# A change to a kernel

A Trainium2 kernel in raw Bass. Each change is traced through the code before it is run; then its result is given, and at the end why.

## The inputs

The reference program's inputs, by name, type and shape:

~~~text
x: float32 [128, 64, 128]
ctx_1024: float32 [128, 64, 128]
mask_SxS2_ik0: int32 [64, 64]
g_xattn: float32 [2]
g_ffn: float32 [2]
L0_xattn_wq: float32 [128, 128]
L0_xattn_bq: float32 [128]
L0_xattn_wk: float32 [128, 128]
L0_xattn_bk: float32 [128]
L0_xattn_wv: float32 [128, 128]
L0_xattn_bv: float32 [128]
L0_xattn_wo: float32 [128, 128]
L0_xattn_bo: float32 [128]
L0_xattn_time_decay: float32 []
L0_ffn_router_ln_scale: float32 [128]
L0_ffn_router_ln_bias: float32 [128]
L0_ffn_router_w: float32 [8, 128]
L0_ffn_router_b: float32 [8]
L0_ffn_expert_ln_scale: float32 [8, 128]
L0_ffn_expert_ln_bias: float32 [8, 128]
L0_ffn_w1: float32 [8, 512, 128]
L0_ffn_b1: float32 [8, 512]
L0_ffn_w2: float32 [8, 128, 512]
L0_ffn_b2: float32 [8, 128]
L1_xattn_w_q: float32 [128, 1024]
L1_xattn_w_k: float32 [128, 1024]
L1_xattn_w_v: float32 [128, 1024]
L1_xattn_out_w: float32 [128, 1024]
L1_xattn_out_b: float32 [128]
L1_ffn_w1: float32 [512, 128]
L1_ffn_conv_w: float32 [512, 1, 3]
L1_ffn_conv_b: float32 [512]
L1_ffn_w2: float32 [128, 512]
~~~

## The kernel

This version passes the check below. Parts that the changes do not touch are left out, as marked.

~~~python
from contextlib import ExitStack
import numpy as np
import concourse.bass as bass
import concourse.mybir as mybir
F32 = mybir.dt.float32
BF16 = mybir.dt.bfloat16
F16 = mybir.dt.float16
I32 = mybir.dt.int32
U32 = mybir.dt.uint32
ALU = mybir.AluOpType
ACT = mybir.ActivationFunctionType
AX = mybir.AxisListType
P = 128
B, S, D = 128, 64, 128
T = B * S
NT = T // P
H = 16
HP = H // 2
DK0 = D // H
DK1 = 64
E, F = 8, 512
FM = F // P
G4 = 4
NG = NT // G4
# ... lines 25 to 38 left out
EXW = 2 * F + D + FM + 2
ROUND = 1.5 * 2.0 ** 23
LOW16 = 26112.0
def wait(eng, sem, value):
    if isinstance(value, int) and value <= 0:
        return
    eng.wait_ge(sem, value)
# ... lines 46 to 51 left out
def build(nc, a, out):
    keep = ExitStack()
    with keep:
# ... lines 55 to 57 left out
        ident = kept("ident", [P, P])
# ... lines 59 to 61 left out
        ffn = {"W1": kept("F_W1", [P, F]), "W2": kept("F_W2", [P, FM, D], BF16), "taps": kept("F_taps", [P, FM, 3]),
               "bias": kept("F_bias", [P, FM]), "scale": kept("F_scale", [P, 2]), "W3": kept("F_W3", [P, 3, F]), "W1b": kept("F_W1b", [P, F], BF16)}
        att = {"WQ": kept("L1WQ", [P, H * DK1]), "WK": kept("L1WK", [P, H * DK1]), "WV": kept("L1WV", [P, H * DK1]),
               "WO": kept("L1WO", [P, HP, D]), "bias": kept("L1bias", [P, S]), "bo": kept("L1bo", [P, D])}
        xs = nc.dram_tensor("rows_in", (SLOTS, D), F32, kind="Internal").ap()
        ys = nc.dram_tensor("rows_out", (SLOTS, D), F32, kind="Internal").ap()
        early = {"yr": kept("yr", [P, EARLY, 2, D]), "x1": kept("x1", [P, 2, D]), "stats": kept("stats1", [P, NT, 6]),
                 "mean": kept("mean1", [P, NT]), "rstd": kept("rstd1", [P, NT]), "nv": [kept(f"nv{i}", [P, NT]) for i in range(3)],
                 "yg": kept("yg", [P, 2, GE, D]), "out": [keep.enter_context(nc.semaphore(f"y_out{u}")) for u in range(2)],
                 "cx": kept("cx", [P, 4, P]), "ctx_in": [keep.enter_context(nc.semaphore(f"ctx_in{u}")) for u in range(4)],
                 "in": [keep.enter_context(nc.semaphore(f"early_in{t}")) for t in range(EARLY)]}
        passed = keep.enter_context(nc.semaphore("passed"))
        with ExitStack() as ctx:
# ... lines 75 to 78 left out
            prep = {"mask": held("maski", [P, S], I32), "W2": held("W2f", [P, FM, D])}
            layer0(nc, a, X, ident, gate, weight, slot, owner, row_group, att, ffn, prep, xs, ys)
            expert_groups(nc, a, ident, gate, owner, row_group, xs, ys, passed, att, ffn, prep, X, weight, slot, early)
        attention_ffn(nc, a, X, ident, gate, att, ffn, weight, slot, ys, early, out)
def layer0(nc, a, X, ident, gate, weight, slot, owner, row_group, att, ffn, prep, xs, ys):
    with ExitStack() as ctx:
# ... lines 85 to 88 left out
        def ps(name, shape):
            return ctx.enter_context(nc.psum_tensor(f"L0{name}", shape, F32))
        scale = float(np.float32(1.0 / np.sqrt(DK0)))
# ... lines 92 to 102 left out
        bias, decay = sb("bias", [P, S]), sb("decay", [P, 1])
        rln, rw, rbias, rank = sb("rln", [P, 2]), sb("rw", [P, 2, E]), sb("rbias", [P, E]), sb("rank", [P, E])
        lnb = sb("lnb", [P, P])
        group_no, before = sb("group_no", [P, NGR]), sb("before", [P, P])
        ones, part = sb("ones", [P, P]), sb("part", [P, P])
        zero = sb("zero", [P, G4 * D])
# ... lines 109 to 117 left out
        sc = sb("sc", [P, 4, H, S])
# ... lines 119 to 142 left out
        W = [sb(f"W{i}", [P, HP, P]) for i in range(3)]
        WT = [att["WK"], att["WQ"], att["WV"]]
        psS = ps("psS", [P, H, S])
        psP = ps("psP", [P, HP, P])
        psX = ps("psX", [P, 4, P])
        psQ = ps("psQ", [P, 4, P])
        psO = ps("psO", [P, 512])
        psR = ps("psR", [P, 512])
        raw_at, rank_at, count_at, out_at = 0, 128, 192, 256
        set_at = out_at
        s = {n: sem(n) for n in [
            "const_in", "route_in", "w_in", "f_in", "gates_done", "masked", "filled", "zeroed", "zero_out", "clear_out", "set_ps", "set_out", "made",
            "norm1_step", "stats_one", "xn_ready", "turn_ps", "turned_out", "qkv_ps", "qkv_ready", "half_ps", "scores_ps", "scores_out",
# ... lines 156 to 161 left out
        LX, LQ, LS, LE, LT, LV, LO, LU, LL = 1, 2, 3, 4, 5, 6, 8, 9, 10
# ... lines 163 to 168 left out
        def turns_of(k):
            return [(j, k - lag) for j, lag in ((0, LX), (1, LV + 1), (2, LU)) if 0 <= k - lag < NT]
# ... lines 171 to 187 left out
        L0_LOADS = [(ident, "ident"), (wk, "wkT0"), (wq, "wqT0"), (wv, "wvT0"), (gate, "gates"), (wo, "woT0"), (bv, "bv0"),
# ... lines 189 to 193 left out
        def _(sp):
# ... lines 195 to 221 left out
            sp.dma_start(xs.rearrange("(g p i) d -> p g (i d)", p=P, i=G4),
                         zero[:].unsqueeze(1).broadcast_to([P, SLOTS // (G4 * P), G4 * D])).then_inc(s["zero_out"], 16)
            sp.dma_start(ys.rearrange("(g p i) d -> p g (i d)", p=P, i=G4),
                         zero[:].unsqueeze(1).broadcast_to([P, SLOTS // (G4 * P), G4 * D])).then_inc(s["clear_out"], 16)
# ... lines 226 to 230 left out
        def _(pe):
            mm = nc.tensor.matmul
            def turn(k):
# ... lines 234 to 236 left out
                for j, t in turns_of(k):
# ... lines 238 to 246 left out
                    last = nc.tensor.transpose(psX[:, j, :], src, ident[:])
                last.then_inc(s["turn_ps"], 1)
            def project_qkv(t):
# ... lines 250 to 259 left out
                mm(psQ[:, 0, :], wq[:], turned[:, (t + LX) % 2, 0, :], start=True, stop=True).then_inc(s["qkv_ps"], 1)
            def score(t, g):
                r = slice(32 * g, 32 * g + 32)
                for b in range(2):
                    q = slice(64 * b, 64 * b + 64)
                    last = mm(psS[q, 4 * g:4 * g + 4, :], QT[r, t % 2, q], KT[r, t % 2, :, q], start=True, stop=True)
                return last
            def scores_even(t):
                wait(pe, s["scores_out"], t)
# ... lines 269 to 275 left out
            def turn_probs(t):
                wait(pe, s["exp_ready"], t + 1)
                wait(pe, s["PT_ready"], t)
                for j in range(HP):
                    last = nc.tensor.transpose(psP[:, j, :], sc[:, t % 4, 2 * j:2 * j + 2, :].rearrange("q h k -> q (h k)"),
                                               ident[:])
# ... lines 282 to 290 left out
            def route(k):
# ... lines 292 to 295 left out
                if 0 <= t < NT:
                    wait(pe, s["turned_out"], t + LV + 1 + 1 - LX)
# ... lines 298 to 300 left out
                if 0 <= t < NT:
                    wait(pe, s["turned_out"], t + LU + 1 - LX)
# ... lines 303 to 316 left out
            def turn_weight(n):
# ... lines 318 to 320 left out
                for i in range(4):
                    c = 4 * (n % 2) + i
                    last = nc.tensor.transpose(psP[:, c, :], W[n // 2][:, c, :], ident[:])
                last.then_inc(s["prod_ps"], 1)
            def set_out_bias():
                nc.tensor.transpose(psR[:, set_at:set_at + P], bv[:], ident[:]).then_inc(s["set_ps"], 1)
# ... lines 327 to 363 left out
        def _(act):
            def take_turned(k):
# ... lines 366 to 370 left out
                wait(act, s["qkv_ps"], min(k - 2 - LX + 1, NT))
                if k - 2 >= LV + 1:
                    wait(act, s["route_ps"], route_jobs(k - 2 + LL - LU if k - 2 >= LU else k - 2 + LO - LV - 1))
                nc.scalar.activation(turned[:, k % 2, lo:hi, :], psX[:, lo:hi, :], ACT.Copy).then_inc(s["turned_out"], 1)
            def take_qkv(t):
# ... lines 376 to 379 left out
                for i in range(4):
                    nc.scalar.activation(KT[:, t % 2, i, :], psQ[:, 1, :], ACT.Identity, bias=bkm[:, i:i + 1],
                                         scale=one_of_4[:, i:i + 1])
                for p in range(2):
                    r = slice(64 * p, 64 * p + 64)
                    last = nc.scalar.activation(V[r, t % 6, :, :, DK0 * p:DK0 * p + DK0],
                                                psQ[r, 2, :].rearrange("k (b j d) -> k b j d", b=2, d=DK0), ACT.Copy)
                last.then_inc(s["qkv_ready"], 1)
            def exps(t):
                wait(act, s["shifted"], t + 1)
                nc.scalar.activation(sc[:, t % 4, :, :], sc[:, t % 4, :, :], ACT.Exp, scale=scale).then_inc(s["exp_ready"], 1)
            def take_probs(t):
                wait(act, s["PT_ps"], t + 1)
                wait(act, s["pv_ps"], t - 1)
                nc.scalar.activation(PT[:, t % 2, :, :], psP[:], ACT.Copy).then_inc(s["PT_ready"], 1)
            def take_weight(n):
                act.wait_ge(s["prod_ps"], n + 1)
                c = 4 * (n % 2)
                nc.scalar.activation(WT[n // 2][:, c * P:(c + 4) * P], psP[:, c:c + 4, :].rearrange("f j h -> f (j h)"),
                                     ACT.Copy).then_inc(s["prod_out"], 1)
# ... lines 400 to 405 left out
            for k in range(STEPS):
# ... lines 407 to 409 left out
                if 0 <= k - LT < NT:
                    take_probs(k - LT)
                if 0 <= k - LE < NT:
                    exps(k - LE)
# ... lines 414 to 418 left out
        def _(dve):
# ... lines 420 to 422 left out
            def wide(v, n):
                return v.unsqueeze(2).broadcast_to([P, n, E])
# ... lines 425 to 461 left out
            def layernorm(t):
                wait(dve, s["norm1_step"], norm1_done[chunk(t)])
                wait(dve, s["turn_ps"], t - 1)
                vec.tensor_scalar(xn[:, t % 2, :], X[:, t, :], mean[:, t:t + 1], rstd[:, t:t + 1], ALU.subtract,
                                  ALU.mult).then_inc(s["xn_ready"], 1)
            def add_bias(t):
                wait(dve, s["scores_ps"], t + 1)
                wait(dve, s["PT_ps"], t - 3)
                vec.tensor_tensor(sc[:, t % 4, :, :], psS[:], bias[:].unsqueeze(1).broadcast_to([P, H, S]),
                                  ALU.add).then_inc(s["scores_out"], 1)
            def tops(t):
                dve.wait_ge(s["scores_out"], t + 1)
# ... lines 474 to 479 left out
            def divide(t):
# ... lines 481 to 484 left out
                by = rden[:, t % 2, :].rearrange("q (j p) -> q j p", p=2).unsqueeze(3).broadcast_to([P, HP, 2, DK0])
# ... lines 486 to 490 left out
            def new_stats(t):
                dve.wait_ge(s["x_new"], t + 1)
                vec.bn_stats(stats2[:, t, :], X[:, t, :]).then_inc(s["x_stats"], 1)
            def route(r, i):
# ... lines 495 to 499 left out
                ranks = rank[:].unsqueeze(1).broadcast_to([P, n, E])
# ... lines 501 to 540 left out
                elif i == 19:
                    dve.wait_ge(s["raw_taken"], r + 1)
                    ins = vec.scalar_tensor_tensor(lg, lg, 1.0, rbias[:].unsqueeze(1).broadcast_to([P, n, E]), ALU.mult, ALU.add)
# ... lines 544 to 614 left out
            def set_masks():
                dve.wait_ge(s["const_in"], 16 * len(L0_LOADS))
                vec.tensor_scalar(bias[:], bias[:], decay[:, 0:1], -1.0 / scale, ALU.mult, ALU.mult).then_inc(s["made"], 1)
# ... lines 618 to 627 left out
            def set_router():
# ... lines 629 to 631 left out
                vec.tensor_copy(lnb[:], rln[:, 1:2].broadcast_to([P, P])).then_inc(s["made"], 1)
# ... lines 633 to 642 left out
            def set_table():
# ... lines 644 to 652 left out
                for h in range(2):
                    vec.tensor_scalar(coef[:, h, :], group_no[:, 0:E], expert[:, h:h + 1], None, ALU.is_lt)
                    vec.tensor_scalar(same[:, h, :], group_no[:, 0:E], expert[:, h:h + 1], -1000.0, ALU.is_equal, ALU.mult)
                    vec.tensor_copy(values4[:, h, :], pair[:, h:h + 1].broadcast_to([P, P]))
                    ins = vec.tensor_copy(values4[:, 2 + h, :], expert[:, h:h + 1].broadcast_to([P, P]))
# ... lines 658 to 665 left out
            for k in range(STEPS):
                if 0 <= k - LS < NT:
                    add_bias(k - LS)
                if 0 <= k < NT:
                    layernorm(k)
# ... lines 671 to 679 left out
                if 0 <= k - LO < NT:
                    add_x(k - LO)
                    new_stats(k - LO)
# ... lines 683 to 703 left out
            vec.tensor_tensor(chosen8[:], coef[:], more[:].unsqueeze(1).broadcast_to([P, 2, E]), ALU.mult)
# ... lines 705 to 718 left out
            link(vec.tensor_tensor(from9[:], group_no[:, 0:NSING].unsqueeze(2).broadcast_to([P, NSING, E + 1]),
                                   start9[:].unsqueeze(1).broadcast_to([P, NSING, E + 1]), ALU.is_ge))
            link(vec.tensor_reduce(owner_s[:], from9[:, :, 1:E + 1], AX.X, ALU.add))
            link(vec.tensor_tensor(from9[:], from9[:], move9[:].unsqueeze(1).broadcast_to([P, NSING, E + 1]), ALU.mult))
# ... lines 723 to 735 left out
        def _(pool):
            def shift(t):
                pool.wait_ge(s["top_ready"], t + 1)
                nc.gpsimd.tensor_tensor(sc[:, t % 4, :, :], sc[:, t % 4, :, :], top[:, t % 2, :].unsqueeze(2).broadcast_to([P, H, S]),
# ... lines 740 to 772 left out
def expert_groups(nc, a, ident, gate, owner, row_group, xs, ys, passed, att, ffn, prep, X, weight, slot, early):
    with ExitStack() as ctx:
# ... lines 775 to 778 left out
        W = GE * P
# ... lines 780 to 791 left out
        o2, ob2, ob1, oln = F, 2 * F, 2 * F + D, 2 * F + D + FM
# ... lines 793 to 795 left out
        W1, W2q, taps, wmean, W3 = ffn["W1"], ffn["W2"], ffn["taps"], ffn["scale"], ffn["W3"]
# ... lines 797 to 824 left out
        def _(pe):
            mm = nc.tensor.matmul
            def turn(t, u, w):
                wait(pe, x_in[w], 2 * (t - w) + 16)
                wait(pe, s["xT_ready"], t)
                for i in range(blocks(t)):
                    last = nc.tensor.transpose(psX[:, i * P:(i + 1) * P], xg[:, w, i, :], ident[:])
# ... lines 832 to 870 left out
        def _(dve):
# ... lines 872 to 877 left out
            def take_y(t, u, w):
# ... lines 879 to 881 left out
                nc.vector.tensor_tensor(yg[:, u, 0:n, :], psY[:, u, 0:n, :],
                                        wx[:, w, ob2:ob2 + D].unsqueeze(1).broadcast_to([P, n, D]),
# ... lines 884 to 890 left out
            def prepare(t, u, w):
                if not isinstance(t, int):
                    return
                scale = float(np.float32(1.0 / np.sqrt(DK1)))
# ... lines 895 to 898 left out
                elif t == 1:
                    vec.tensor_scalar(bias[:], maski[:], 0.0, -1e9 / scale, ALU.is_equal, ALU.mult)
                    vec.tensor_scalar(bo[:], bo[:], gate[:, 2:3], None, ALU.mult)
                    vec.tensor_scalar(WO[:], WO[:], gate[:, 2:3], None, ALU.mult)
                elif t == 2:
                    dve.wait_ge(sum_ps, 1)
                    link(vec.tensor_scalar(wmean[:], psw[:, 0:2], 1.0 / (F * D), 1e-5, ALU.mult, ALU.max))
# ... lines 906 to 916 left out
                elif t == 5:
                    for j in range(3):
                        for m in range(FM):
                            n[0] += 1
                            vec.tensor_scalar(diag[:, j, m, :], ident[:], taps[:, m, j:j + 1], None, ALU.mult).then_inc(prep_step, 1)
# ... lines 922 to 926 left out
            def collect(t, u, w):
                i = early_tile(t)
                if i is None:
                    return
                dve.wait_ge(early_in[i], 32)
                link(vec.scalar_tensor_tensor(x1[:, i % 2, :], yr[:, i, 0, :], weight[:, i, 0:1], X[:, i, :], ALU.mult, ALU.add))
                link(vec.scalar_tensor_tensor(X[:, i, :], yr[:, i, 1, :], weight[:, i, 1:2], x1[:, i % 2, :], ALU.mult, ALU.add))
                link(vec.bn_stats(stats1[:, i, :], X[:, i, :]))
# ... lines 935 to 951 left out
            stepped(NGR, [(0, take_x), (3, collect), (2, take_y), (3, early_norm), (1, prepare)])
        @block.gpsimd
        def _(pool):
# ... lines 955 to 962 left out
            def fetch(t, u, w):
                i = early_tile(t)
                if i is None:
                    return
                if i == 0:
                    for v in range(2):
                        pool.wait_ge(y_out[v], 16 * ((EARLY_AT - 3 - v) // 2))
                for k in range(2):
                    nc.gpsimd.indirect_dma_start(yr[:, i, k, :], None, ys,
                                                 bass.IndirectOffsetOnAxis(ap=slot[:, i, k:k + 1].bitcast(U32), axis=0)
                                                 ).then_inc(early_in[i], 16)
            stepped(NGR, [(0, fetch), (0, store)])
def attention_ffn(nc, a, X, ident, gate, att, ffn, weight, slot, ys, early, out):
    with ExitStack() as ctx:
# ... lines 977 to 980 left out
        def ps(name, shape):
            return ctx.enter_context(nc.psum_tensor(f"L1{name}", shape, F32))
        scale = float(np.float32(1.0 / np.sqrt(DK1)))
        WQ, WK, WV, WO, bias, bo = att["WQ"], att["WK"], att["WV"], att["WO"], att["bias"], att["bo"]
        W1, W2q, taps, cb, wmean, W3 = ffn["W1b"], ffn["W2"], ffn["taps"], ffn["bias"], ffn["scale"], ffn["W3"]
        W = G4 * P
# ... lines 987 to 993 left out
        sc = sb("sc", [P, SR, H, S])
# ... lines 995 to 1000 left out
        xd = sb("xd", [P, 2, G4, D])
        xq = sb("xq", [P, 2, G4, D])
        xqT = sb("xqT", [P, 2, W])
        xi = sb("xi", [P, 2, G4, D], BF16)
        xiT = sb("xiT", [P, 2, W], BF16)
        step = sb("step", [P, 2, W])
        identb, identh = sb("identb", [P, P], BF16), sb("identh", [P, P], F16)
        am, inv, scl, mul = (sb(n, [P, NT]) for n in ("am", "inv", "scl", "mul"))
# ... lines 1009 to 1014 left out
        psS = ps("psS", [P, 2, HP, S])
        psY = ps("psY", [P, 2, 512])
        psT = ps("psT", [P, 2, 4, P])
        psM = ps("psM", [P, 4, P])
        psF = ps("psF", [P, 512])
        s = {n: sem(n) for n in [
            "consts", "x_one", "x_mid", "x_mid_stats", "norm1_step", "xn_ready", "xnT_ps", "xnT_ready", "k_ps", "k_ready", "q_ps", "q_ready",
            "v_ps", "v_ready", "scores_ps", "scores_out", "top_ready", "shifted", "exp_ready", "den_ready", "rden_ready",
            "probs_ready", "PT_ps", "PT_ready", "pv_ps", "OT_ready", "out_ps", "bo_added", "x_new", "x_stats",
            "norm2_step", "xq_ready", "x_ps", "xqT_ready", "steps_ps", "steps_ready", "h_ps", "h_scaled", "c_act", "c_1", "conv", "th_ready", "hs_ready",
# ... lines 1025 to 1028 left out
        collects = {}
        for t in range(EARLY, NT):
            collects.setdefault(max(1 + (t - EARLY) // 2, t - 13), []).append(t)
        fetches = {k - 1: ts for k, ts in collects.items()}
        LN, LX, LV, LT, LO = 0, 1, 2, 3, 4
        FN, FX, FH, FT, FB = 7, 10, 11, 16, 17
        LAST = NT + LT
        FIRST_DIRECT = NT - 2 * G4
        INT_GROUPS = FIRST_DIRECT // G4
        UNITS = range(LAST - FB, NT)
        DIRECT_AT = {50: [56], 51: [57], 52: [58], 53: [59], 55: [60], 56: [61], 57: [62], 58: [63]}
        XQ_AT = 53
        NORM_OPS, FFN_OPS = 17, 25
        def chunk(t):
            return next(c for c, (lo, hi) in enumerate(NORMS) if lo <= t < hi)
        def flat(ps):
# ... lines 1045 to 1051 stand in the diff
                return f"S{t % 2}", flat(psS[:, t % 2, :, :])
            if stage == "turn":
                return f"T{t % 2}", flat(psT[:, t % 2, :, :])
            if stage == "back":
                return f"Y{t % 2}", psY[:, t % 2, :]
            return "M", psM[:, 2, :]
        def halves(ps, dt):
            v = (flat(ps) if len(ps.shape) == 3 else ps).bitcast(dt)
            return v[:, 0:W]
        def tile(k, lag):
            return k - lag if 0 <= k - lag < NT else None
# ... lines 1063 to 1079 left out
        def _(pe):
            mm = nc.tensor.matmul
            freed = {"M": None, "F": None, "T0": (s["OT_ready"], 2 * NT), "T1": (s["OT_ready"], 2 * NT),
                     "Y0": (s["v_ready"], 2 * NT), "Y1": (s["v_ready"], 2 * NT), "S0": (s["scores_out"], NT), "S1": (s["scores_out"], NT)}
            def take_bank(bank, sem, value):
                if freed[bank]:
                    pe.wait_ge(*freed[bank])
                freed[bank] = (sem, value)
            def turn_x(t):
                pe.wait_ge(s["xn_ready"], t + 1)
                take_bank("M", s["xnT_ready"], t + 1)
                nc.tensor.transpose(psM[:, 0, :], xn[:, t % 2, :], ident[:]).then_inc(s["xnT_ps"], 1)
# ... lines 1092 to 1099 left out
            def project_q(t, c):
                pe.wait_ge(s["xnT_ready"], t + 1)
                pe.wait_ge(s["k_ready"], 2 * t + c + 1)
                for i in range(4):
                    j = 4 * c + i
                    last = mm(psY[:, c, i * P:(i + 1) * P], WQ[:, j * P:(j + 1) * P], xnT[:, t % 2, :], start=True, stop=True)
                last.then_inc(s["q_ps"], 1)
            def project_v(t, b):
                pe.wait_ge(s["q_ready"], min(2 * (t + 1) + b + 1, 2 * NT))
                for p in range(2):
                    rhs = WV[:].rearrange("f (j p d) -> f p j d", p=2, d=DK1)[:, p, :, :]
                    last = mm(psY[64 * p:64 * p + 64, b, :], cx[:, t % CR, 64 * b:64 * b + 64], rhs, start=True, stop=True)
                last.then_inc(s["v_ps"], 1)
# ... lines 1113 to 1118 stand in the diff
                        for b in range(2):
                            q = slice(64 * b, 64 * b + 64)
                            last = mm(psS[q, p, j, :], QT[r, t % 2, j, q], KT[r, t % 2, j, q], start=True, stop=True)
                last.then_inc(s["scores_ps"], 1)
            def turn_probs(t, c):
                if c == 0:
                    pe.wait_ge(s["probs_ready"], t + 1)
                wait(pe, s["OT_ready"], 2 * (t - 1) + c + 1)
                for i in range(4):
                    j = 4 * c + i
                    last = nc.tensor.transpose(psT[:, c, i, :], sc[:, t % SR, 2 * j:2 * j + 2, :].rearrange("q h k -> q (h k)"),
                                               ident[:])
                last.then_inc(s["PT_ps"], 1)
            def values(t):
                pe.wait_ge(s["v_ready"], 2 * t + 2)
                pe.wait_ge(s["PT_ready"], 2 * t + 2)
                for i in range(HP // 2):
                    for b in range(2):
                        q = slice(64 * b, 64 * b + 64)
                        for e in range(2):
                            for p in range(2):
                                r = slice(64 * p, 64 * p + 64)
                                last = mm(psT[64 * e:64 * e + 64, p, i, q], V[r, t % 2, b, 2 * i + e, :],
# ... lines 1142 to 1168 stand in the diff
                pe.wait_ge(s["xqT_ready"], g + 1)
                name, ps = bank("hidden", n)
                take_bank(name, s["conv"], n + 1)
                mm(ps, W1[:, m * P:(m + 1) * P], xiT[:, g % 2, :], start=True, stop=True).then_inc(s["h_ps"], 1)
            def hidden_and_conv(n):
                g, m = n // FM, n % FM
                pe.wait_ge(s["xqT_ready"], g + 1)
                name, ps = bank("hidden", n)
                take_bank(name, s["hs_ready"], n + 1)
                of = slice(m * P, (m + 1) * P)
                x, h = (v.rearrange("f (b i) -> f b i", i=S) for v in (xqT[:, g % 2, :], ps))
                mm(ps, W3[:, 1, of], xqT[:, g % 2, :], start=True, stop=False)
                mm(h[:, :, 1:S], W3[:, 0, of], x[:, :, 0:S - 1], start=False, stop=False)
                mm(h[:, :, 0:S - 1], W3[:, 2, of], x[:, :, 1:S], start=False, stop=True).then_inc(s["h_ps"], 1)
            def turn_h(t):
                g, i = t // G4, t % G4
                pe.wait_ge(s["hs_ready"], FM * (g + 1))
                name, ps = bank("turn", t)
                take_bank(name, s["z_out"], t + 1)
                for m in range(FM):
                    last = nc.tensor.transpose(ps[:, m * P:(m + 1) * P], hs[:, g % 2, m, i * P:(i + 1) * P], ident[:])
                last.then_inc(s["t_ps"], 1)
            def turn_back(t):
                pe.wait_ge(s["z_out"], t + 1)
                name, ps = bank("back", t)
                take_bank(name, s["q_out"], t + 1)
                ps = halves(ps, F16)
                for m in range(FM):
                    low = z[:, t % 2, m, :].bitcast(F16).rearrange("q (f h) -> q f h", h=2)[:, :, 0]
                    last = nc.tensor.transpose(ps[:, m * P:(m + 1) * P], low, identh[:])
                last.then_inc(s["b_ps"], 1)
            def project(t):
                pe.wait_ge(s["q_out"], t + 1)
                name, ps = bank("project", t)
                take_bank(name, s["x_fin"], t + 1)
                for m in range(FM):
                    last = mm(ps[:, 0:D], qT[:, t % 2, m, :], W2q[:, m, :], start=(m == 0), stop=(m == FM - 1))
                last.then_inc(s["o_ps"], 1)
            pe.wait_ge(s["consts"], 1)
            for k in range(LAST):
                tx, tv, tt = tile(k, LX), tile(k, LV), tile(k, LT)
                n, th, tb = tile(k, FH), tile(k, FT), tile(k, FB)
                if tx is not None:
                    project_k(tx, 0)
                if tt is not None:
                    turn_probs(tt, 0)
                if tx is not None:
                    turn_x(tx)
                if tt is not None:
                    turn_probs(tt, 1)
                if tx is not None:
                    project_k(tx, 1)
                if n is not None:
# ... lines 1222 to 1246 stand in the diff
                if t + 1 < NT:
                    turn_h(t + 1)
                for n in DIRECT_AT.get(t, []):
                    hidden_and_conv(n)
                turn_back(t)
                if t > UNITS[0]:
                    project(t - 1)
                if t == XQ_AT:
                    turn_xq(NG - 1)
            project(NT - 1)
        @block.scalar
        def _(act):
            def take_xnT(t):
                act.wait_ge(s["xnT_ps"], t + 1)
                wait(act, s["q_ps"], 2 * (t - 2) + 2)
                nc.scalar.activation(xnT[:, t % 2, :], psM[:, 0, :], ACT.Copy).then_inc(s["xnT_ready"], 1)
            def take_k(t, c):
                act.wait_ge(s["k_ps"], 2 * t + c + 1)
                wait(act, s["scores_ps"], t - 1)
                nc.scalar.activation(KT[:, t % 2, 4 * c:4 * c + 4, :], psY[:, c, :].rearrange("f (j k) -> f j k", j=4),
                                     ACT.Copy).then_inc(s["k_ready"], 1)
            def take_q(t, c):
                act.wait_ge(s["q_ps"], 2 * t + c + 1)
                nc.scalar.activation(QT[:, t % 2, 4 * c:4 * c + 4, :], psY[:, c, :].rearrange("f (j k) -> f j k", j=4),
                                     ACT.Copy).then_inc(s["q_ready"], 1)
            def take_v(t, b):
                act.wait_ge(s["v_ps"], 2 * t + b + 1)
                wait(act, s["pv_ps"], t - 1)
                nc.scalar.activation(V[:, t % 2, b, :, :], psY[:, b, :].rearrange("k (j d) -> k j d", j=HP),
                                     ACT.Copy).then_inc(s["v_ready"], 1)
            def exps(t):
                act.wait_ge(s["shifted"], t + 1)
                nc.scalar.activation(sc[:, t % SR, :, :], sc[:, t % SR, :, :], ACT.Exp, scale=scale).then_inc(s["exp_ready"], 1)
            def take_probs(t, c):
                act.wait_ge(s["PT_ps"], 2 * t + c + 1)
                wait(act, s["pv_ps"], t - 1)
                nc.scalar.activation(PT[:, t % 2, 4 * c:4 * c + 4, :], psT[:, c, :, :], ACT.Copy).then_inc(s["PT_ready"], 1)
            def take_o(t, c):
                act.wait_ge(s["pv_ps"], t + 1)
                wait(act, s["out_ps"], t - 1)
                nc.scalar.activation(OT[:, t % 2, 4 * c:4 * c + 4, :], psT[:, c, :, :], ACT.Copy).then_inc(s["OT_ready"], 1)
            def take_xqT(g):
                act.wait_ge(s["x_ps"], g + 1)
                wait(act, s["h_ps"], FM * (g - 1))
                ps = bank("xq", G4 * g)[1]
                if g < INT_GROUPS:
                    nc.scalar.activation(xiT[:, g % 2, :], halves(ps, BF16), ACT.Copy).then_inc(s["xqT_ready"], 1)
                else:
                    nc.scalar.activation(xqT[:, g % 2, :], ps, ACT.Copy).then_inc(s["xqT_ready"], 1)
# ... lines 1296 to 1302 stand in the diff
                wait(act, s["hs_ready"], n - FM + 1)
                nc.scalar.activation(hc[:, m, :], bank("hidden", n)[1], ACT.Identity, bias=cb[:, m:m + 1],
                                     scale=taps[:, m, 1:2]).then_inc(s["c_act"], 1)
            def tanh(n):
                g, m = n // FM, n % FM
                act.wait_ge(s["conv"], n + 1)
                wait(act, s["t_ps"], G4 * (g - 1))
                nc.scalar.activation(hs[:, g % 2, m, :], hc[:, m, :], ACT.Tanh, scale=0.5).then_inc(s["th_ready"], 1)
            def silu(n):
                g, m = n // FM, n % FM
                act.wait_ge(s["h_ps"], n + 1)
                wait(act, s["t_ps"], G4 * (g - 1))
                nc.scalar.activation(hs[:, g % 2, m, :], bank("hidden", n)[1], ACT.Silu, bias=cb[:, m:m + 1]).then_inc(s["hs_ready"], 1)
            def rounding(t):
                act.wait_ge(s["scl_ready"], t + 1)
                wait(act, s["b_ps"], t - 1)
                nc.scalar.activation(z[:, t % 2, :, :].rearrange("q m f -> q (m f)"), bank("turn", t)[1], ACT.Identity, bias=nround[:, 0:1],
                                     scale=scl2[:, t:t + 1]).then_inc(s["z_out"], 1)
            def take_z(t):
                act.wait_ge(s["b_ps"], t + 1)
                wait(act, s["o_ps"], t - 1)
                nc.scalar.activation(qT[:, t % 2, :, :].rearrange("f m q -> f (m q)"), halves(bank("back", t)[1], F16), ACT.Identity,
                                     bias=nround[:, 1:2]).then_inc(s["q_out"], 1)
            act.wait_ge(s["consts"], 1)
# ... lines 1327 to 1360 stand in the diff
                if k >= FX and (k - FX) % G4 == 0 and k - FX < NT:
                    take_xqT((k - FX) // G4)
                    if (k - FX) // G4 < INT_GROUPS:
                        take_steps((k - FX) // G4)
            rounding(LAST - 1 - FT)
            tanh(FIRST_DIRECT - 1)
            for t in UNITS:
                if t + 1 < NT:
                    rounding(t + 1)
                for n in DIRECT_AT.get(t, []):
                    silu(n)
                take_z(t)
                if t == XQ_AT:
                    take_xqT(NG - 1)
        @block.vector
        def _(dve):
            vec = nc.vector
            steps1, steps2 = [0], [0]
            done1, done2 = [0] * len(NORMS), [0] * NG
            def wide(v, n):
                return v.unsqueeze(2).broadcast_to([P, n, D])
            def collect(t):
                dve.wait_ge(rows_in[t % YR], 32 * (t // YR) + 32)
                vec.scalar_tensor_tensor(x1[:, t % 2, :], yr[:, t % YR, 0, :], weight[:, t, 0:1], X[:, t, :], ALU.mult,
                                         ALU.add).then_inc(s["x_one"], 1)
                dve.wait_ge(s["x_one"], t - EARLY + 1)
                vec.scalar_tensor_tensor(X[:, t, :], yr[:, t % YR, 1, :], weight[:, t, 1:2], x1[:, t % 2, :], ALU.mult,
                                         ALU.add).then_inc(s["x_mid"], 1)
                dve.wait_ge(s["x_mid"], t - EARLY + 1)
                vec.bn_stats(stats1[:, t, :], X[:, t, :]).then_inc(s["x_mid_stats"], 1)
# ... lines 1391 to 1422 left out
            def ffn_in(g, i):
                at = slice(G4 * g, G4 * g + G4)
                x = xd[:, g % 2, :, :]
                if i == 0:
                    dve.wait_ge(s["x_stats"], G4 * g + G4)
# ... lines 1428 to 1431 left out
                elif i == 17:
                    for j in range(G4):
                        t = G4 * g + j
# ... lines 1435 to 1439 left out
                elif i == 20:
                    ins = vec.tensor_scalar(inv[:, at], am[:, at], 1e-5, 1.0 / 127.0, ALU.max, ALU.mult)
                elif i == 21:
                    ins = vec.reciprocal(scl[:, at], inv[:, at])
                elif i == 22:
                    ins = vec.tensor_tensor(mul[:, at], scl[:, at], rstd2[:, at], ALU.mult)
                elif i == 23:
                    for j in range(G4):
                        t = G4 * g + j
                        ins = vec.tensor_scalar(xd[:, g % 2, j, :], xd[:, g % 2, j, :], mul[:, t:t + 1], ROUND, ALU.mult, ALU.add)
                else:
                    wait(dve, s["x_ps"], g - 1)
                    if g < INT_GROUPS:
                        vec.tensor_scalar(xi[:, g % 2, :, :], x, ROUND, None, ALU.subtract).then_inc(s["xq_ready"], 1)
                        return
                    vec.scalar_tensor_tensor(xq[:, g % 2, :, :], x, ROUND, wide(inv[:, at], G4), ALU.subtract,
# ... lines 1456 to 1460 left out
            def small(k, j):
                for c, (lo, hi) in enumerate(NORMS):
                    if c > 0 and lo - 3 <= k < lo:
                        jobs = range(6 * (k - lo + 3), min(6 * (k - lo + 3) + 6, NORM_OPS))
                    else:
                        continue
                    for i in jobs:
                        if (i - jobs[0]) * 5 // len(jobs) == j:
                            norm1(c, i)
                for g in range(NG):
                    first = 9 * (k - (G4 * g + FN))
                    for i in range(max(first, 0), min(first + 9, FFN_OPS)):
                        if (i - first) * 5 // 9 == j:
                            ffn_in(g, i)
            def layernorm(t):
                wait(dve, s["norm1_step"], done1[chunk(t)])
                wait(dve, s["xnT_ps"], t - 1)
                vec.tensor_scalar(xn[:, t % 2, :], X[:, t, :], mean1[:, t:t + 1], rstd1[:, t:t + 1], ALU.subtract,
                                  ALU.mult).then_inc(s["xn_ready"], 1)
            def add_bias(t):
                dve.wait_ge(s["scores_ps"], t + 1)
                wait(dve, s["PT_ps"], 2 * (t - SR) + 2)
                vec.tensor_tensor(sc[:, t % SR, :, :].rearrange("q (j p) k -> q p j k", p=2), psS[:],
                                  bias[:].unsqueeze(1).unsqueeze(1).broadcast_to([P, 2, HP, S]),
                                  ALU.add).then_inc(s["scores_out"], 1)
            def tops(t):
                dve.wait_ge(s["scores_out"], t + 1)
# ... lines 1488 to 1496 left out
            def add_x(t):
                dve.wait_ge(s["out_ps"], t + 1)
                dve.wait_ge(s["bo_added"], t + 1)
                vec.tensor_tensor(X[:, t, :], psM[:, 1, :], X[:, t, :], ALU.add).then_inc(s["x_new"], 1)
            def new_stats(t):
                dve.wait_ge(s["x_new"], t + 1)
                vec.bn_stats(stats2[:, t, :], X[:, t, :]).then_inc(s["x_stats"], 1)
            def scale(n):
                g = n // FM
                dve.wait_ge(s["h_ps"], n + 1)
                dve.wait_ge(s["steps_ready"], g + 1)
                h = bank("hidden", n)[1]
                vec.tensor_tensor(h, h, step[:, g % 2, :], ALU.mult).then_inc(s["h_scaled"], 1)
            def conv_left(n):
                m = n % FM
                dve.wait_ge(s["c_act"], n + 1)
                h = bank("hidden", n)[1].rearrange("f (b i) -> f b i", i=S)
                c = hc[:, m, :].rearrange("f (b i) -> f b i", i=S)
                vec.scalar_tensor_tensor(c[:, :, 1:S], h[:, :, 0:S - 1], taps[:, m, 0:1], c[:, :, 1:S], ALU.mult,
                                         ALU.add).then_inc(s["c_1"], 1)
            def conv_right(n):
                m = n % FM
                dve.wait_ge(s["c_1"], n + 1)
                h = bank("hidden", n)[1].rearrange("f (b i) -> f b i", i=S)
                c = hc[:, m, :].rearrange("f (b i) -> f b i", i=S)
                vec.scalar_tensor_tensor(c[:, :, 0:S - 1], h[:, :, 1:S], taps[:, m, 2:3], c[:, :, 0:S - 1], ALU.mult,
# ... lines 1523 to 1528 left out
            def largest(t):
                dve.wait_ge(s["t_ps"], t + 1)
                vec.tensor_reduce(am2[:, t:t + 1], bank("turn", t)[1], AX.X, ALU.max, apply_absolute_value=True).then_inc(s["am_done"], 1)
# ... lines 1532 to 1539 left out
            def residual(t):
                dve.wait_ge(s["inv_ready"], t + 1)
                dve.wait_ge(s["o_ps"], t + 1)
                vec.scalar_tensor_tensor(X[:, t, :], bank("project", t)[1][:, 0:D], inv2[:, t:t + 1], X[:, t, :], ALU.mult,
                                         ALU.add).then_inc(s["x_fin"], 1)
            vec.memset(nround[:, 0:1], ROUND + LOW16)
            vec.memset(nround[:, 1:2], -1536.0)
            vec.tensor_scalar(identb[:], ident[:], 1.0, None, ALU.mult)
            vec.tensor_scalar(identh[:], ident[:], 1.0, None, ALU.mult).then_inc(s["consts"], 1)
# ... lines 1549 to 1580 stand in the diff
                    largest(th)
                    scales(th)
            LAST_NORM = {50: range(11, 18), 51: range(18, 23), 52: range(23, FFN_OPS)}
            new_stats(NT - 1)
            for i in range(6):
                ffn_in(NG - 1, i)
            twice_silu(FIRST_DIRECT - 1)
            for i in range(6, 11):
                ffn_in(NG - 1, i)
            for t in UNITS:
# ... lines 1591 to 1593 left out
                for i in LAST_NORM.get(t, []):
                    ffn_in(NG - 1, i)
                if t > UNITS[0]:
                    residual(t - 1)
            residual(NT - 1)
        @block.gpsimd
        def _(pool):
            def broad(v):
                return v.unsqueeze(2).broadcast_to([P, H, S])
# ... lines 1603 to 1612 left out
                nc.gpsimd.tensor_tensor(X[:, t, :], X[:, t, :], bo[:], ALU.add).then_inc(s["bo_added"], 1)
            def fetch(t):
                wait(pool, s["x_mid"], t - YR + 1 - EARLY)
                for k in range(2):
                    nc.gpsimd.indirect_dma_start(yr[:, t % YR, k, :], None, ys,
                                                 bass.IndirectOffsetOnAxis(ap=slot[:, t, k:k + 1].bitcast(U32), axis=0)
                                                 ).then_inc(rows_in[t % YR], 16)
            for u in range(2):
# ... lines 1621 to 1634 stand in the diff
                    shift(tx)
def kernel(x, ctx_1024, mask_SxS2_ik0, g_xattn, g_ffn, L0_xattn_wq, L0_xattn_bq, L0_xattn_wk, L0_xattn_bk, L0_xattn_wv,
           L0_xattn_bv, L0_xattn_wo, L0_xattn_bo, L0_xattn_time_decay, L0_ffn_router_ln_scale, L0_ffn_router_ln_bias,
           L0_ffn_router_w, L0_ffn_router_b, L0_ffn_expert_ln_scale, L0_ffn_expert_ln_bias, L0_ffn_w1, L0_ffn_b1,
           L0_ffn_w2, L0_ffn_b2, L1_xattn_w_q, L1_xattn_w_k, L1_xattn_w_v, L1_xattn_out_w, L1_xattn_out_b, L1_ffn_w1,
           L1_ffn_conv_w, L1_ffn_conv_b, L1_ffn_w2):
    import concourse.bacc as bacc
    from concourse.bass_utils import run_bass_kernel_spmd
    n = np.asarray
    def rows(v):
        return np.broadcast_to(n(v).reshape(1, -1), (P, n(v).size))
    pos = np.arange(P)
    g = np.stack([n(g_xattn)[0], n(g_ffn)[0], n(g_xattn)[1], n(g_ffn)[1]])
    ins = {
        "x": n(x).reshape(T, D), "ctxT": n(ctx_1024).reshape(T, D).T, "gates": rows(g),
        "ident": np.eye(P, dtype=np.float32),
        "one_of_4": (pos[:, None] // DK0 % 4 == np.arange(4)[None, :]).astype(np.float32),
        "distance": np.abs(pos[:, None] % S - np.arange(S)[None, :]).astype(np.float32),
# ... lines 1653 to 1659 left out
        "experts": np.concatenate([
            n(L0_ffn_w1).transpose(0, 2, 1), n(L0_ffn_w2).reshape(E, D, FM, P).transpose(0, 3, 2, 1).reshape(E, P, F),
            np.broadcast_to(n(L0_ffn_b2)[:, None, :], (E, P, D)), n(L0_ffn_b1).reshape(E, FM, P).transpose(0, 2, 1),
# ... lines 1663 to 1679 left out
    return r.results[0]["out_0"].reshape(B, S, D)
~~~

## The check

Each version is built for the chip and then run in the instruction-level simulator with its race detector on. The run must end, and the outputs must be finite and agree with the reference within bounds. A version can fail by a data race, a semaphore race, a deadlock, NaN or inf, wrong values, a read of memory that it has not written, or a refusal by the build. The simulator fills memory that was never written with NaN and refuses most reads of bytes that still belong to an earlier tile. The race detector takes semaphore waits and drains, with what follows from them, as order. Queue order serves between TensorE's matmuls and transposes, except in the row-tile case below; on another engine it does not order a compute instruction's write after an earlier compute instruction's read, whatever the distance. It also counts as data races, when nothing orders them, two engines on one PSUM bank and 32-partition quadrant, reads included; two matmuls from different row tiles of one tiling mode into one bank and quadrant; and two Pool instructions in which different Q7 cores both read or both write the same 16 partitions, the cores being counted from each operand's start partition. A wait on an engine's compute instruction covers its earlier compute instructions. Most reads of SBUF or PSUM bytes last written under another tensor's name are refused, padding included.

## Change 1, to the kernel above

~~~diff
--- before.py
+++ after.py
@@ -1045,7 +1045,9 @@
             return ps.rearrange("p i f -> p (i f)")
         def bank(stage, t):
             if stage == "xq":
-                return ("M", psM[:, 2:4, :]) if t // G4 < INT_GROUPS else ("F", psF[:, :])
+                return ("S", flat(psS[:, 0, :, :])) if t // G4 < INT_GROUPS else ("F", psF[:, :])
+            if stage == "steps":
+                return "S", flat(psS[:, 1, :, :])
             if t + {"hidden": FH, "turn": FT, "back": FB, "project": FB}[stage] < LAST:
                 return ("M", psM[:, 2:4, :]) if stage == "back" else ("F", psF[:, :])
             if stage == "hidden":
@@ -1113,6 +1115,9 @@
             def scores(t):
                 pe.wait_ge(s["q_ready"], 2 * t + 2)
                 wait(pe, s["scores_out"], t)
+                g = min((t + LX - FX - 1) // G4 + 1, INT_GROUPS)
+                wait(pe, s["xqT_ready"], g)
+                wait(pe, s["steps_ready"], g)
                 for j in range(HP):
                     for p in range(2):
                         r = slice(64 * p, 64 * p + 64)
@@ -1142,27 +1147,30 @@
                                           PT[r, t % 2, 2 * i + e, q], start=True, stop=True)
                 last.then_inc(s["pv_ps"], 1)
             def project_out(t):
-                pe.wait_ge(s["OT_ready"], 2 * t + 2)
                 take_bank("M", s["x_new"], t + 1)
                 for i in range(HP):
+                    if i % 4 == 0:
+                        pe.wait_ge(s["OT_ready"], 2 * t + i // 4 + 1)
                     last = mm(psM[:, 1, :], OT[:, t % 2, i, :], WO[:, i, :], start=(i == 0), stop=(i == HP - 1))
                 last.then_inc(s["out_ps"], 1)
             def turn_xq(g):
                 pe.wait_ge(s["xq_ready"], g + 1)
                 name, ps = bank("xq", G4 * g)
-                take_bank(name, s["xqT_ready"], g + 1)
                 if g < INT_GROUPS:
+                    pe.wait_ge(s["scores_out"], min(G4 * g + FX - LX + 1, NT))
                     ps = halves(ps, BF16)
+                else:
+                    take_bank(name, s["xqT_ready"], g + 1)
                 x, eye = (xi, identb) if g < INT_GROUPS else (xq, ident)
                 for i in range(G4):
                     last = nc.tensor.transpose(ps[:, i * P:(i + 1) * P], x[:, g % 2, i, :], eye[:])
                 last.then_inc(s["x_ps"], 1)
             def turn_steps(g):
                 pe.wait_ge(s["xq_ready"], g + 1)
-                take_bank("F", s["steps_ready"], g + 1)
+                ps = bank("steps", G4 * g)[1]
                 for i in range(G4):
                     t = G4 * g + i
-                    last = nc.tensor.transpose(psF[:, i * P:(i + 1) * P], inv[:, t:t + 1].broadcast_to([P, P]), ident[:])
+                    last = nc.tensor.transpose(ps[:, i * P:(i + 1) * P], inv[:, t:t + 1].broadcast_to([P, P]), ident[:])
                 last.then_inc(s["steps_ps"], 1)
             def hidden(n):
                 g, m = n // FM, n % FM
@@ -1222,25 +1230,26 @@
                     hidden(n)
                 if tx is not None:
                     project_q(tx, 0)
+                if tb is not None:
+                    turn_back(tb)
+                if tx is not None:
+                    project_q(tx, 1)
                 if tt is not None:
                     values(tt)
                 if tx is not None:
-                    project_q(tx, 1)
-                if tb is not None:
-                    turn_back(tb)
+                    scores(tx)
                 if tv is not None:
                     project_v(tv, 0)
                     project_v(tv, 1)
-                if tx is not None:
-                    scores(tx)
                 if tb is not None:
                     project(tb)
-                if k >= FX and (k - FX) % G4 == 0 and k - FX < NT:
+                if k >= FX and (k - FX) % G4 == 0 and INT_GROUPS <= (k - FX) // G4 < NG:
                     turn_xq((k - FX) // G4)
-                if k >= FX and (k - FX) % G4 == 0 and (k - FX) // G4 < INT_GROUPS:
-                    turn_steps((k - FX) // G4)
                 if tt is not None:
                     project_out(tt)
+                if k >= FX and (k - FX) % G4 == 0 and (k - FX) // G4 < INT_GROUPS:
+                    turn_xq((k - FX) // G4)
+                    turn_steps((k - FX) // G4)
                 if th is not None:
                     turn_h(th)
             for t in UNITS:
@@ -1296,7 +1305,7 @@
             def take_steps(g):
                 act.wait_ge(s["steps_ps"], g + 1)
                 wait(act, s["h_scaled"], FM * (g - 1))
-                nc.scalar.activation(step[:, g % 2, :], psF[:, :], ACT.Copy).then_inc(s["steps_ready"], 1)
+                nc.scalar.activation(step[:, g % 2, :], bank("steps", G4 * g)[1], ACT.Copy).then_inc(s["steps_ready"], 1)
             def centre(n):
                 m = n % FM
                 act.wait_ge(s["h_scaled"], n + 1)
@@ -1327,34 +1336,32 @@
             for k in range(LAST):
                 tx, tv, tt = tile(k, LX), tile(k, LV), tile(k, LT)
                 n, n2, th, tb = tile(k, FH), tile(k, FH + 1), tile(k, FT), tile(k, FB)
+                if tv is not None:
+                    exps(tv)
                 if tx is not None:
                     take_k(tx, 0)
-                if tt is not None:
-                    take_probs(tt, 0)
                 if tile(k - 1, FT) is not None:
                     rounding(tile(k - 1, FT))
                 if tx is not None:
                     take_xnT(tx)
                 if tt is not None:
+                    take_probs(tt, 0)
                     take_probs(tt, 1)
                 if tx is not None:
                     take_k(tx, 1)
-                if tv is not None:
-                    exps(tv)
                 if n is not None:
                     centre(n)
                 if tx is not None:
                     take_q(tx, 0)
+                if n2 is not None:
+                    tanh(n2)
+                if tx is not None:
+                    take_q(tx, 1)
+                if tb is not None:
+                    take_z(tb)
                 if tt is not None:
                     take_o(tt, 0)
-                if tx is not None:
-                    take_q(tx, 1)
-                if tt is not None:
                     take_o(tt, 1)
-                if n2 is not None:
-                    tanh(n2)
-                if tb is not None:
-                    take_z(tb)
                 if tv is not None:
                     take_v(tv, 0)
                     take_v(tv, 1)
@@ -1549,32 +1556,32 @@
             for k in range(LAST):
                 tx, tv, tt, to = tile(k, LX), tile(k, LV), tile(k, LT), tile(k, LO)
                 n, n2, th, tb = tile(k, FH), tile(k, FH + 1), tile(k, FT), tile(k, FB)
-                if to is not None:
-                    new_stats(to)
-                for t in collects.get(k, []):
-                    collect(t)
-                small(k, 0)
-                if tile(k, LN) is not None:
-                    layernorm(k)
-                if n is not None:
-                    scale(n)
-                small(k, 1)
-                small(k, 2)
                 if tv is not None:
                     sums(tv)
                     invert(tv)
+                if to is not None:
+                    new_stats(to)
+                small(k, 0)
+                if n is not None:
+                    scale(n)
+                if tile(k, LN) is not None:
+                    layernorm(k)
+                small(k, 1)
                 if n is not None:
                     conv_left(n)
                     conv_right(n)
-                small(k, 3)
                 if n2 is not None:
                     twice_silu(n2)
-                small(k, 4)
-                if tb is not None:
-                    residual(tb)
+                for t in collects.get(k, []):
+                    collect(t)
+                small(k, 2)
                 if tx is not None:
                     add_bias(tx)
                     tops(tx)
+                small(k, 3)
+                if tb is not None:
+                    residual(tb)
+                small(k, 4)
                 if tt is not None:
                     add_x(tt)
                 if th is not None:
@@ -1621,14 +1628,10 @@
                 pool.wait_ge(early["out"][u], 16 * ((NGR + 1 - u) // 2))
             for k in range(LAST):
                 tx, tv = tile(k, LX), tile(k, LV)
-                if k >= 6:
-                    for t in fetches.get(k, []):
-                        fetch(t)
                 if tv is not None:
                     normalise(tv)
-                if k < 6:
-                    for t in fetches.get(k, []):
-                        fetch(t)
+                for t in fetches.get(k, []):
+                    fetch(t)
                 if tile(k, LN) is not None:
                     add_bo(k)
                 if tx is not None:
~~~

### Trace

1. Diff in order.
- `bank`: "xq" for g < INT_GROUPS moves from psM[:, 2:4] to psS[:, 0]; new "steps" is psS[:, 1].
- `scores`: adds waits on `xqT_ready` and `steps_ready`.
- `project_out`: `OT_ready` is waited in two halves, after `take_bank("M", ...)`.
- `turn_xq`: integer groups wait `scores_out` in place of `take_bank`.
- `turn_steps` and `take_steps`: psF becomes the steps bank.
- PE, ACT and DVE loops are reordered. On Pool every fetch follows `normalise`.

2. Constants. T = 8192 and NT = 64, NG = 16. `LAST = NT + LT` = 67, so k runs 0..66. FIRST_DIRECT = 56, INT_GROUPS = 14, UNITS = 50..63. psS [P,2,8,64] F32 is 4096 bytes, two banks: psS[:,0] is one and psS[:,1] the other. Eight banks are in use as before: S 2, Y 2, T 2, M 1, F 1.

3. Shapes. `flat(psS[:, 0, :, :])` is [P,512] F32. `halves` sees two dimensions, bitcasts to BF16 [P,1024] and cuts 0:512. Four bf16 transposes fill columns 0..511, and `take_xqT` reads exactly those. The steps transposes write 512 F32 columns and `take_steps` reads 512. Transpose outputs keep the input dtype, which the Trainium skill's PSUM page permits. No accumulation group is open in either bank.

4. Can a transpose land on unread scores? For g = 0, k = 10, PE issues `scores(9)` earlier in the step. `turn_xq(0)` waits `scores_out` >= min(0+10-1+1, 64) = 10, which is `add_bias(9)`. Middle g = 6, k = 34: scores(33), wait 34. Last g = 13, k = 62: scores(61), wait 62. `turn_steps` follows on the same queue behind that wait. The value matches the latest tile each time.

5. Can later scores overwrite before ACT reads? At t = 9, (9+1-11)//4+1 = 0 and `wait` returns. At t = 10 it is 1, so `scores(10)` at k = 11 waits for both copies of group 0. t = 13 also gives 1; t = 14 gives 2, its transposes being issued at k = 14. At t = 62, 52//4+1 = 14. ACT reads bank 0 while PE may write bank 1, but those are different banks. DVE reads psS again only after `scores_ps`, which follows both ACT copies. The new waits in `scores` close this hazard.

6. Tail hidden units use S0/S1 for n >= 56 with freed `(scores_out, NT)`. Value 64 implies scores(63), which implies both sems reached 14, so the ACT reads are covered too.

7. Bank M now passes turn_x -> turn_back -> project_out. turn_back waits `xnT_ready`; project_out waits `q_out`; the next turn_x waits `x_new`. The half waits: i = 0 waits 2t+1, i.e. `take_o(t,0)` which wrote OT 0..3; i = 4 waits 2t+2. No other matmul enters M between i = 0 and 7, so accumulation is intact.

8. Bank F: hidden(n) waits `z_out`, project waits `conv`, turn_h waits `x_fin`. At k = 66, `turn_xq(14)` satisfies 14 <= 14 < 16, waits x_fin 50 and sets F to xqT_ready 15; turn_h(50) waits that. Removing steps from F leaves no gap in the chain.

9. Deadlock, PE against ACT, middle k = 30 (tx 29, tv 28, tt 27, n 19, n2 18, th 14, tb 13). ACT: exps(28) needs shift from step 29; take_k(29,0); rounding(13) needs scales from step 29; take_xnT(29) needs turn_x; take_probs(27,0/1) needs both turn_probs, issued around turn_x without needing those copies; take_k(29,1); centre(19) needs hidden and scale; take_q(29,0), tanh(18), take_q(29,1). take_z(13) needs turn_back, issued between the two project_q. take_o needs `values(27)`, placed after project_q(29,1). take_v needs project_v after scores(29), which waits q_ready 60, given by the earlier take_q. Each wait points upward in the other queue.

10. DVE at k = 30: sums(28) needs exps(28), first on ACT. scale(19) needs hidden(19), which does not need layernorm(30). conv needs centre(19). twice_silu(18) needs tanh(18), which needs conv from step 29 and q_ps. add_bias(29) needs scores(29), whose group waits concern steps up to 26. residual(13) needs project(13), which needs conv(19) and take_z(13). add_x(27) needs project_out, not residual. At k = 34, turn_xq(6) needs add_bias(33) and xq_ready 7 from k = 33 (ops 18..24). No cycle appears.

11. Coverage formerly supplied by order. take_q writes QT without waiting on scores, but take_k(tx,0) still precedes it and waits `scores_ps` t-1. A write of rden in invert(t) follows exp_ready(t), hence shift(t) and Pool's normalise(t-1), so an earlier rden reader has finished. PT, OT, z, qT, hs, hc and V carry explicit waits or the same covering predecessors. turn_steps reads inv after xq_ready.

12. `ffn_in(g,0)` waits x_stats 4g+4 at k = 4g+7; new_stats(4g+3) runs there before small(k,0). Still satisfied.

13. collect moves behind small(k,0) and small(k,1). norm1 of chunk c starts at k = lo-3. Is its last tile collected in that same step? Collect step is max(1+(t-EARLY)//2, t-13). By the second term a chunk of 8 has t = lo+7 at lo-6, three steps ahead; a chunk of 11 would tie and stop DVE on itself. NORMS, EARLY and norm1's wait are left out, so this is open, though no printed line produces a tie.

14. Pool: fetch(t) waits x_mid of collect(t-YR), an earlier or at worst the same step. In that step, DVE work before collect needs only exps of the prior shift and PE/ACT work, not shift(tx). rows_in for collect at k comes from the fetch at k-1. normalise(tv) needs exps and invert, now first on their queues. No loop is formed.

15. Forecast: the riskiest new access is the transpose into psS banks, closed by `pe.wait_ge(s["scores_out"], ...)` before it and the two group waits in `scores` after it. No printed fault was found. The remainder of doubt lies with the moved collect against unseen NORMS, which would be a deadlock. A pass is expected.

Verdict before the run: it passes the check (chance of passing: 82 in 100).

### Result

The version passed the check. It also gave the right result on a Trainium2 chip.

## Why change 1 passed

A near version deadlocked:

~~~text
DeadlockException: Deadlock detected!
simulate(): machine quiescent with 21 timeline(s) still parked — deadlock:
  core 0 I-15103: parked on SemWait { wait: SyncWait { sync_type: semaphore, id: 214, ant_name: Some("L1v_ps"), wait_mode: sem_ge_imm, wait_value: Some(14), wait_reg: None }, receive_overhead_ns: 0 }
  core 0 I-16137: parked on SemWait { wait: SyncWait { sync_type: semaphore, id: 207, ant_name: Some("L1xn_ready"), wait_mode: sem_ge_imm, wait_value: Some(8), wait_reg: None }, receive_overhead_ns: 12 }
[cut]
~~~

From that version to this one:

~~~diff
--- before.py
+++ after.py
@@ -1560,9 +1560,9 @@
                     sums(tv)
                     invert(tv)
+                if to is not None:
+                    new_stats(to)
                 small(k, 0)
                 if n is not None:
                     scale(n)
-                if to is not None:
-                    new_stats(to)
                 if tile(k, LN) is not None:
                     layernorm(k)
~~~

The easiest break is in the DVE loop. `ffn_in(g, 0)` executes `dve.wait_ge(s["x_stats"], G4 * g + G4)`, and the increments it needs come from `new_stats` on that same queue. `small(k, 0)` issues operation 0 of group g at k = 4g + 7. With LO = 4, that is exactly the step in which `new_stats(to)` handles tile 4g + 3, the group's fourth tile. So `new_stats(to)` must stand before `small(k, 0)`, and here it does.

The near version places it after `small(k, 0)` and `scale(n)`. At k = 7 the DVE then waits for `x_stats` 4 with only tiles 0 to 2 counted, and the fourth increment lies behind the wait. It never reaches `layernorm(7)`, which would raise `xn_ready` to 8. The message shows that value missing: `L1xn_ready` parked at 8, which is `turn_x(7)` on PE. The cut message does not show the `x_stats` wait itself. The `L1v_ps` wait for 14 needs `project_v(6, 1)`, which PE issues after `turn_x(7)`. Its waiter is likely in left-out lines.

The rule comes from the code: a queue cannot pass a wait whose increment it issues later. The psS reuse is ordered by the `scores_out` wait in `turn_xq` and the two group waits in `scores`.

The trace in hindsight. Step 12 decides the near case: it places `ffn_in(g,0)` at k = 4g+7 and has `new_stats(4g+3)` run before `small(k,0)`. Steps 4 and 5 recount correctly: waits of 10, 34 and 62, then group counts 0, 1, 1, 2 and 14. Step 15 called the psS transpose the riskiest access; no printed run tests removal of its waits. Step 13 was left open because NORMS, EARLY and norm1's wait are left out, and it used only the `t-13` term of the max. The pass settles that no such tie stops the DVE. Step 11's claim about rden and step 14's about `normalise` also rested partly on left-out lines.

To carry over. When calls in a software-pipelined loop are reordered, find each wait whose increment is issued by the same engine, and compute the step of both; if they share a step, the increment must be issued first.
